# A change to a kernel

A Trainium2 kernel in raw Bass. Each change is traced through the code before it is run; then its result is given, and at the end why.

## The inputs

From the reference program:

~~~python
kernel_name = 'mk_sandwich_d2_jaxref_r8_c45b1c'
~~~

The reference program's inputs, by name, type and shape:

~~~text
L0_attn_X: float32 [2, 1024, 256]
L0_attn_Wq: float32 [256, 256]
L0_attn_bq: float32 [256]
L0_attn_Wk: float32 [256, 256]
L0_attn_bk: float32 [256]
L0_attn_Wv: float32 [256, 256]
L0_attn_bv: float32 [256]
L0_attn_Wo: float32 [256, 256]
L0_attn_bo: float32 [256]
L0_ffn_w_gate: int8 [256, 1024]
L0_ffn_w_up: int8 [256, 1024]
L0_ffn_w_down: int8 [1024, 256]
L0_ffn_s_gate: float32 [1024]
L0_ffn_s_up: float32 [1024]
L0_ffn_s_down: float32 [256]
L1_attn_W: float32 [256, 768]
L1_attn_b: float32 [768]
L1_ffn_w1: float32 [1024, 256]
L1_ffn_b1: float32 [1024]
L1_ffn_w2: float32 [256, 1024]
L1_ffn_b2: float32 [256]
~~~

## The kernel

This version passes the check below. Parts that the changes do not touch are left out, as marked.

~~~python
from contextlib import ExitStack
import numpy as np
from concourse import mybir
F32 = mybir.dt.float32
F16 = mybir.dt.float16
BF16 = mybir.dt.bfloat16
I8 = mybir.dt.int8
ALU = mybir.AluOpType
ACT = mybir.ActivationFunctionType
AX_X = mybir.AxisListType.X
P = 128
HEADS = 16
QUAD = 4
BANK = 512
EPS = 1e-5
QUANT_EPS = 1e-8
XS = 16.0
WS = 64.0
QS = 16.0
FS = 1.0 / 16.0
BIG = 3.0e38
TWICE_QQ = float(np.array([QS * QS] * 2, np.float16).view(np.float32)[0])
class Tally:
    def __init__(self, sem, step=1):
        self.sem, self.step, self.count, self.value = sem, step, 0, {}
    def mark(self, *key):
        self.count += self.step
        self.value[key] = self.count
def sandwich(nc, x_in, wq, wk, wv, wo, bqk, bv, bo, wg, wu, wd, sg, su, sd, w2, b2qkv, w1t, b1, w2t, b2, out):
    B, S, D = x_in.shape
    TOK = B * S
    NT = TOK // P
    CH = BANK
    TC = CH // P
    NC = TOK // CH
    CB = S // CH
    KC = D // P
    DH = D // HEADS
    INTER = 4 * wg.shape[1]
    FB = INTER // P
    NQ = HEADS // QUAD
    NQUADS = B * NQ
    KT = S // P
    NST = 3
    assert D == KC * P and DH * 8 == P and QUAD * 32 == P and CB == 2 and NC == 4
    whole = ExitStack()
    with whole:
        def sem(name):
            return whole.enter_context(nc.semaphore(name))
        def sb(stack, name, shape, dt):
            return stack.enter_context(nc.sbuf_tensor(name, shape, dt))
        def pb(stack, name, shape, dt):
            return stack.enter_context(nc.psum_tensor(name, shape, dt))
# ... lines 54 to 75 left out
        minus_half = sb(whole, "minus_half", [P, 8], F32)
        xn = sb(whole, "xn", [P, 2, TC, D], F32)
# ... lines 78 to 80 left out
        stats_x = sb(whole, "stats_x", [P, TC, 6], F32)
        mv_o = sb(whole, "mv_o", [P, TC, 2], F32)
        rstd_o = sb(whole, "rstd_o", [P, TC], F32)
        mv_x = sb(whole, "mv_x", [P, TC, 2], F32)
        rstd_x = sb(whole, "rstd_x", [P, TC], F32)
        scratch = nc.dram_tensor("qk_scratch", [HEADS, 4 * DH, TOK], F16, kind="Internal")
        den_scr = nc.dram_tensor("den_scratch", [NQUADS, QUAD, S], F32, kind="Internal")
        rec_scr = nc.dram_tensor("rec_scratch", [NQUADS, QUAD, S], F32, kind="Internal")
# ... lines 89 to 108 left out
        step_sem = {"dve": dve_step, "pool": pool_step, "act": act_step}
        def then(engine, name, instruction):
            steps[name] += 1
            instruction.then_inc(step_sem[name], 1)
            engine.wait_ge(step_sem[name], steps[name])
        def ln_rows(dve, mv, stats, tiles):
            for i, t in enumerate(tiles):
                last = nc.vector.bn_stats(stats[:, i, :], t)
            then(dve, "dve", last)
            for i in range(len(tiles)):
                last = nc.vector.bn_aggr(mv[:, i, :], stats[:, i, :])
            return last
        life = ExitStack()
        VW = DH + 1
        assert (NQUADS - 1) % NST == 1
        LOADS = (((0, slice(0, 2 * DH)), (2 * DH, slice(0, DH))),
                 ((0, slice(2 * DH, 3 * DH)), (DH, slice(2 * DH, 4 * DH))))
        QK_ROWS, ROWS = 3 * DH, 3 * DH + 2
        HALF = P // 2
# ... lines 128 to 188 left out
        QC, NPROBS = CH // 2, 6
        CQ = S // QC
# ... lines 191 to 197 left out
        KINDS = [([(t, 0, 4)], (slice(t, t + 1), 0)) for t in range(TC, KT)]
# ... lines 199 to 201 left out
        DIAGONAL = len(KINDS) - 2
        PAIRS = [(pair, kind) for pair in range(2) for kind in range(len(KINDS))]
        MAXES = 2 * len(PAIRS)
        assert sum(n for k in KINDS for _, _, n in k[0]) == KT * (KT + 1) // 2
        UNITS = [(c, j) for c in range(CQ) for j in range(QC // P * (c + 1))]
        NU = len(UNITS)
        DIAGS = [u for u, (c, j) in enumerate(UNITS) if j >= QC // P * c]
        ENDS = [u for u, (c, j) in enumerate(UNITS) if c % 2 and j == QC // P * (c + 1) - 1]
        JOBS = [("q", 2, 3), ("v", 2, 1), ("q", 3, 0), ("q", 3, 1), ("v", 3, 0), ("q", 3, 2), ("q", 3, 3), ("v", 3, 1)]
        PIECES_AT = {job: (4 * n + 4, 4 * n + 6) for n, job in enumerate(JOBS)}
        ROUND = "PVPSSVPSPSVPVPSSVPVSPSVSPVSPVVSPSVPSVSPVSPVSPVVSSPVPVSPVVS"
        assert [ROUND.count(kind) for kind in "SPV"] == [NU, len(PAIRS), NU]
        LEAD = 6
        LAG = 4
        MAX_AT = 16
        SPLIT_AT = min(u for u in DIAGS if u >= MAX_AT)
# ... lines 218 to 237 left out
        def width(u):
            c, j = UNITS[u]
            first = max(QC * c, P * j)
            return first, QC * (c + 1) - first
        def scores_at(u, slot):
            w = width(u)[1]
            return ps_s[:, slot, :, 0:2 * w].rearrange("p h (a n) -> p a h n", a=2)
        def max_slot(i, n):
            return (i * (MAXES + 1) + n) % 3
# ... lines 247 to 249 left out
        NH, NA = 6, 4
        xt_hi = sb(ph, "xt_hi2", [P, 2, KC, CH], F16)
        xt_lo = sb(ph, "xt_lo2", [P, 2, KC, CH], F16)
# ... lines 253 to 267 left out
        ps_blk = [ps[:, 2 * i:2 * i + 2, :] for i in range(2)]
        ORDER = []
        for word in (
                "WO:0.0 WO:0.1 WO:0.2 WO:0.3 STAT0:0 ADD0:0 LNS1:0 LNN1:0 TURN1:0 LOW1:0 GU:0.0 GU:0.1 WO:1.0 WO:1.1 "
                "RECIP:7 GU:0.2 WO:1.2 STAT0:1 WO:1.3 GU:0.3 NORM:7 GU:0.4 ADD0:1 LNS1:1 GU:0.5 GU:0.6 GU:0.7 TURN1:1 "
                "WO:2.0 LNN1:1 LOW1:1 WO:2.1 WO:2.2 GU:1.0 GU:1.1 WO:2.3 GU:1.2 DOWN1:0.0 STAT0:2 DOWN1:0.1 DOWN1:0.2 "
                "DOWN1:0.3 WO:3.0 ADD0:2 LNS1:2 GU:1.3 SCALE1:0 LNN1:2 STAT1:0 GU:1.4 ADD1:0 WO:3.1 WO:3.2 GU:1.5 STAT0:3 "
                "WO:3.3 TURN1:2 GU:1.6 LOW1:2 GU:1.7 GU:2.0 GU:2.1 GU:2.2 ADD0:3 GU:2.3 DOWN1:1.0 DOWN1:1.1 GU:2.4 LNS1:3 "
                "LNN1:3 DOWN1:1.2 GU:2.5 LNS2:0 TURN1:3 GU:2.6 GU:2.7 LOW1:3 DOWN1:1.3 GU:3.0 SCALE1:1 LNN2:0 STAT1:1 "
                "GU:3.1 GU:3.2 TURN2:0 ADD1:1 GU:3.3 GU:3.4 GU:3.5 DOWN1:2.0 GU:3.6 LNS2:1 DOWN1:2.1 GU:3.7 DOWN1:2.2 "
                "DOWN1:2.3 LOW2:0 DOWN1:3.0 DOWN1:3.1 SCALE1:2 STAT1:2 ADD1:2 LNN2:1 LNS2:2 SCALE1:3 DOWN1:3.2 STAT1:3 "
                "QKV:0.0 LOW2:1 DOWN1:3.3 TURN2:1 KV:0 QKV:0.1 QKV:0.2 QKV:1.0 LNN2:2 ADD1:3 QKV:1.1 QKV:1.2 TURN2:2 "
                "LNS2:3 QKV:2.0 BACK:0 TURN2:3 KV:1 QKV:2.1 LOW2:2 LNN2:3 FACTOR:0 QKV:2.2 STAT2:0 LOW2:3 QKV:3.0 ADD2:0 "
                "KV:2 LNS3:0 STAT2:1 BACK:1 LNN3:0 ADD2:1 QKV:3.1 QKV:3.2 KV:3 LOW3:0 FACTOR:1 TURN3:0 LNS3:1 UP:0.0 "
                "STAT2:2 BACK:2 UP:0.1 UP:0.2 LNN3:1 ADD2:2 LNS3:2 LOW3:1 TURN3:1 UP:0.3 BACK:3 STAT2:3 UP:1.0 LNN3:2 "
                "UP:1.1 ADD2:3 UP:1.2 LNS3:3 TURN3:2 UP:1.3 DOWN3:0.0 DOWN3:0.1 DOWN3:0.2 LOW3:2 LNN3:3 STAT3:0 UP:2.0 "
                "DOWN3:0.3 UP:2.1 TURN3:3 ADD3:0 UP:2.2 UP:2.3 DOWN3:1.0 DOWN3:1.1 DOWN3:1.2 UP:3.0 DOWN3:1.3 UP:3.1 "
                "LOW3:3 DOWN3:2.0 STAT3:1 UP:3.2 UP:3.3 DOWN3:2.1 ADD3:1 DOWN3:2.2 DOWN3:2.3 DOWN3:3.0 STAT3:2 DOWN3:3.1 "
                "DOWN3:3.2 STAT3:3.0 DOWN3:3.3 ADD3:2 STAT3:3.1 STAT3:3.2 ADD3:3.0 ADD3:3.1 ADD3:3.2 ").split():
            kind, at = word.split(":")
            ORDER.append((kind, *(int(n) for n in at.split("."))))
        LAST = NU * (NQUADS - 1)
        EARLY_TILE = {LAST - LAG + i: i for i in range(TC)}
        EARLY_TURN = LAST + 16
        FIRST, LATE = ORDER[:TC + 6], ORDER[TC + 6:]
        assert FIRST[0][0] == "WO" and FIRST[-2][0] == "TURN1"
        SLOTTED = ("WO", "TURN1", "DOWN1", "TURN2", "BACK", "TURN3", "DOWN3")
        TILED = ("WO", "DOWN1", "DOWN3")
# ... lines 296 to 298 left out
        NPAIR = {"GU": FB, "QKV": 3, "UP": FB // 2}
        BLOCKED = [s for s in ORDER if s[0] in NPAIR]
        pair_use = {s: n for n, s in enumerate(BLOCKED)}
        def numbered(*kinds):
            return {s: n for n, s in enumerate(s for s in ORDER if s[0].rstrip("0123") in kinds)}
        PARTS = (slice(0, 2), slice(2, 3), slice(3, 4))
        outs, lns, turns = numbered("STAT"), numbered("LNN"), numbered("TURN")
        adds = {("STAT" + s[0][-1], *s[1:]): n + 1 for s, n in numbered("ADD").items()}
        def part_of(s):
            return slice(0, TC) if len(s) == 2 else PARTS[s[2]]
        LATE_ADDS = [s for s in ORDER if s[0] == "ADD3" and s[1] >= NC // 2]
        scaled = {("STAT3", *s[1:]): n + 1 for n, s in enumerate(LATE_ADDS)}
        def moments(s):
            return (stats_o, mv_o, rstd_o) if len(s) == 2 else (stats_l, mv_l, rstd_l)
        def scaled_in(s):
            return y if len(s) == 2 else y_l
        HIDDEN = [(s[0], s[1], f) for s in BLOCKED if s[0] != "QKV"
# ... lines 316 to 318 left out
        BEFORE = {"LNS1": "STAT0", "LNS2": "STAT1", "LNS3": "STAT2", "GU": "TURN1", "QKV": "TURN2", "UP": "TURN3",
                  "STAT0": "WO", "STAT1": "DOWN1", "STAT2": "BACK", "STAT3": "DOWN3", "DOWN1": "GU", "DOWN3": "UP"}
        slot_free = sem("slot_free")
        x_final = sem("x_final")
        used = {n: s for s, n in slot_use.items()}
        freed, last_reads = {}, 0
# ... lines 325 to 345 left out
        GATED = with_lag("GU", 1)
        HIGH = with_lag("GU", 1)
        LOW = with_lag("GU", 4) | with_lag("UP", 2)
        xn_turned = [filled[t] for t in turns]
        def high_half(engine, m):
            n = hiddens[HIDDEN[m][0:2]]
            engine.wait_ge(h32_done, m + 1)
            if n >= 2 and HIDDEN[m][2] == 0:
                engine.wait_ge(slot_made, down_made[n - 2])
            nc.scalar.activation(h_hi[:, n % 2, HIDDEN[m][2], :], h32[:, m % NH, :], ACT.Copy).then_inc(hi_done, 1)
        slot_made = sem("slot_made")
        pair_made = sem("pair_made")
        out_stats = sem("out_stats")
        out_rstd = sem("out_rstd")
        x_stats = sem("x_stats")
        x_rstd = sem("x_rstd")
        xn_ready = sem("xn_ready")
        turn_hi = sem("turn_hi")
        silu_done = sem("silu_done")
        h32_done = sem("h32_done")
        hi_done = sem("hi_done")
        lo_done = sem("lo_done")
# ... lines 368 to 386 left out
        def slot_index(n):
            return 0 if n < 2 else n % 2
        def slot_of(s):
            return ps_slot[slot_index(slot_use[s[0:2]])]
        def tile_of(source, i):
            if source == ("DOWN3", NC - 1) and i == TC - 1:
                return ps[:, 0, 0:D]
            return slot_of(source)[:, i * D:(i + 1) * D]
        def pair_of(key):
            return ps_blk[pair_use[key] % 2]
        with nc.Block() as block:
            @block.sync
            def _(sp):
# ... lines 400 to 416 left out
                def max_rows(i):
                    sp.wait_ge(max_split, i + 1)
                    for r in range(2):
                        sp.dma_start(q_st[i % NST][QK_ROWS + r:P:HALF].rearrange("f p (t n) -> f (p t) n", n=P),
                                     max_hl[:, i % 2, r, :]).then_inc(max_rows_in[i % 2], 16)
                def store_den(i):
                    sp.wait_ge(o_copied, CB * (i + 1))
                    sp.dma_start(den_scr[i], o_sb[DH:P:32, i % 2, :]).then_inc(den_out, 16)
                def load_den(i):
                    sp.wait_ge(den_out, 16 * (i + 1))
                    sp.dma_start(den[:, i % 2, :], den_scr[i].rearrange("h (a b) -> (h a) b", b=32)).then_inc(den_in, 16)
                def spread_den(i):
                    sp.wait_ge(rec_done, i + 1)
                    sp.dma_start(rec_scr[i].rearrange("h (a b) -> (h a) b", b=32), den[:, i % 2, :]).then_inc(rec_out, 16)
                    sp.wait_ge(rec_out, 16 * (i + 1))
                    if i >= 2:
                        sp.wait_ge(attn_done, i - 1)
                    for h in range(QUAD):
                        sp.dma_start(rec_b[32 * h:32 * h + 32, i % 2, :],
                                     rec_scr[i, h, :].partition_broadcast(32)).then_inc(rec_in[i % 2], 16)
                def gather(i):
                    sp.wait_ge(attn_done, i + 1)
                    b, g = divmod(i, NQ)
                    for h in range(QUAD):
                        k, row = divmod((QUAD * g + h) * DH, P)
                        sp.dma_start(attn[row:row + DH, k, b * S:(b + 1) * S], o_sb[32 * h:32 * h + DH, i % 2, :])\
                            .then_inc(attn_in[i % 2], 16)
                def load_x(c):
                    src = x_in.rearrange("b (n p) d -> p (b n) d", p=P)[:, TC * c:TC * (c + 1), :]
                    sp.dma_start(x[:, TC * c:TC * (c + 1), :], src).then_inc(x_loaded[c], 16)
                def store_qk(c, blocks):
                    for u in blocks:
                        m = u // 2
                        heads = scratch[m * P // DH:(m + 1) * P // DH, :, c * CH:(c + 1) * CH]
                        for a, made in ((2 * (u % 2), qk_hi), (2 * (u % 2) + 1, qk_lo)):
                            sp.wait_ge(made, 4 * c + u + 1)
                            sp.dma_start(heads[:, a * DH:(a + 1) * DH, :], qk16[:, c % 2, a, m, :]).then_inc(qk_stored[c][m], 16)
# ... lines 454 to 498 left out
                for s in ORDER:
                    if s[0] == "ADD3":
                        n += 1
                        sp.wait_ge(x_final, adds[("STAT3", *s[1:])])
                        tiles = slice(TC * s[1] + part_of(s).start, TC * s[1] + part_of(s).stop)
                        dst = out.rearrange("b (n p) d -> p (b n) d", p=P)[:, tiles, :]
                        sp.dma_start(dst, x[:, tiles, :]).then_inc(stored, 16)
                sp.wait_ge(stored, 16 * n)
            @block.tensor
            def _(pe):
                def take_slot(s):
                    n = slot_use[s[0:2]]
                    if n == 0:
                        pe.wait_ge(max_out, NQUADS)
                        pe.wait_ge(max_read, NQUADS * MAXES)
                    elif n == 3:
                        pe.wait_ge(o_copied, CB * NQUADS)
                    else:
                        pe.wait_ge(*freed[used[n - 1 if n <= 2 else n - 2]])
                    return slot_of(s)
                def take_pair(key):
                    if pair_use[key] >= 2:
                        pe.wait_ge(*pair_freed[pair_use[key] - 2])
                    elif pair_use[key] == 0:
                        pe.wait_ge(exp_done, NU * NQUADS)
                    return pair_of(key)
                def blocks(s, halves):
                    par = turns[(BEFORE[s[0]], s[1])] % 2
                    ps = take_pair(s)
                    for i, (terms, col) in enumerate(halves):
                        cols = slice(col * P, (col + 1) * P)
                        jobs = [(w, r, k) for k in range(KC) for w, r in terms]
                        for j, (w, r, k) in enumerate(jobs):
                            last = nc.tensor.matmul(ps[:, i, :], w[:, k, cols], r[:, par, k, :],
                                                    start=j == 0, stop=j == len(jobs) - 1)
                    last.then_inc(pair_made, 1)
                def project(s):
# ... lines 536 to 548 left out
                    if i == TC - 1:
                        last.then_inc(slot_made, 1)
                def stage(s):
                    kind, c = s[0:2]
                    if kind == "WO":
                        project(s)
                    elif kind.startswith("TURN"):
                        ps = take_slot(s)
                        pe.wait_ge(xn_ready, turns[s] + 1)
                        for i in range(TC):
                            for k in range(KC):
                                last = nc.tensor.transpose(ps[:, k * CH + i * P:k * CH + (i + 1) * P],
                                                           xn[:, turns[s] % 2, i, k * P:(k + 1) * P], ident[:])
                        last.then_inc(slot_made, 1)
                    elif kind in ("GU", "UP", "QKV"):
                        f = s[2]
                        if f == 0:
                            pe.wait_ge(*freed[(BEFORE[kind], c)])
                        if kind == "GU":
                            blocks(s, [([(w, xt_hi), (w, xt_lo)], f) for w in (wg16, wu16)])
                        elif kind == "UP":
# ... lines 570 to 572 left out
                    elif kind in ("DOWN1", "DOWN3"):
# ... lines 574 to 589 left out
                        if i == TC - 1:
                            last.then_inc(slot_made, 1)
                    elif kind == "BACK":
                        ps = take_slot(s)
                        pe.wait_ge(q_scaled, c + 1)
                        for i in range(TC):
                            for k in range(KC):
                                last = nc.tensor.transpose(ps[:, i * D + k * P:i * D + (k + 1) * P],
                                                           qt[:, k, (TC * c + i) * P:(TC * c + i + 1) * P], ident[:])
                        last.then_inc(slot_made, 1)
                def masks(out, half):
                    rows = slice(half * HALF, (half + 1) * HALF)
                    at = half * HALF
                    lower, upper = out[:], out.rearrange("p (b n) -> p b n", n=P)[:, :, HALF:]
                    return ((lower, pick[rows, HALF:HALF + P], behind[rows, :, at:at + P]),
                            (upper, pick[rows, 0:P], behind[rows, :, at:at + HALF]))
# ... lines 606 to 639 left out
                def turn_max(i):
                    pe.wait_ge(max_full, i + 1)
                    nc.tensor.transpose(ps_m[0:QUAD * KT, max_slot(i, MAXES), 0:P],
                                        rowmax[:, i % 2].rearrange("p h t -> p (h t)"), ident[:]).then_inc(max_turned, 1)
# ... lines 644 to 683 left out
                def pieces(stop):
                    start, stop = issued[0], min(stop, NQUADS * MAXES)
                    issued[0] = max(start, stop)
                    for m in range(start, stop, 2):
                        i, k = divmod(m, MAXES)
                        piece_pair(i, k)
                        if k == 0 and i:
                            turn_max(i - 1)
                    if start < NQUADS * MAXES <= stop:
                        turn_max(NQUADS - 1)
                def turn(c):
                    pe.wait_ge(xn_done, c + 1)
                    pe.wait_ge(consts, 3)
                    if c >= 1:
                        pe.wait_ge(xt_lo_done, c)
                    for i in range(TC):
                        for k in range(KC):
                            last = nc.tensor.transpose(ps_t[:, k, i * P:(i + 1) * P], xn[:, c % 2, i, k * P:(k + 1) * P],
                                                       ident[:])
                    last.then_inc(turned, 1)
# ... lines 704 to 752 left out
                def multiply(n):
                    product(*divmod(n, NU))
                    if n in EARLY_TILE:
                        stage(FIRST[EARLY_TILE[n]])
                    elif n == EARLY_TURN - LAG:
                        stage(FIRST[-2])
# ... lines 759 to 773 left out
            def _(act):
                sc = 1.0 / (XS * WS)
                def stage(s):
                    kind, c = s[0:2]
                    if kind.startswith("TURN"):
                        act.wait_ge(slot_made, filled[s])
                        if turns[s] >= 2:
                            before = max(n for b, n in pair_use.items() if turns[(BEFORE[b[0]], b[1])] == turns[s] - 2)
                            act.wait_ge(pair_made, before + 1)
                        nc.scalar.activation(xt_hi[:, turns[s] % 2].rearrange("p k n -> p (k n)"), slot_of(s),
                                             ACT.Copy).then_inc(turn_hi, 1)
                    elif kind == "GU":
                        f, m = s[2], hidden[s]
                        if m == 0:
# ... lines 788 to 792 left out
                        nc.scalar.activation(act_out[:, m % NA, :], pair_of(s)[:, 0, :], ACT.Silu,
                                             scale=sg_sb[:, f:f + 1]).then_inc(silu_done, 1)
                    elif kind == "UP":
                        act.wait_ge(pair_made, pair_use[s] + 1)
                        for f in (2 * s[2], 2 * s[2] + 1):
# ... lines 798 to 800 left out
                            nc.scalar.activation(h32[:, m % NH, :], src, ACT.Gelu,
                                                 bias=b1_sb[:, f:f + 1], scale=1.0 / XS).then_inc(h32_done, 1)
                            if f == 0:
                                act.wait_ge(slot_made, down_made[n - 2])
                            nc.scalar.activation(h_hi[:, n % 2, f, :], src, ACT.Gelu,
                                                 bias=b1_sb[:, f:f + 1], scale=1.0 / XS).then_inc(hi_done, 1)
                    elif kind == "QKV" and s[2] < 2:
                        f = s[2]
# ... lines 809 to 820 left out
                                act.wait_ge(q_done, 4 * c + 2 * f + i)
                            nc.scalar.activation(sq_junk[:], src, ACT.Square, bias=bias, scale=sc,
                                                 accum_out=sums[:, f, i, c:c + 1]).then_inc(q_done, 1)
                    elif s in LATE_ADDS:
                        stat = ("STAT3", *s[1:])
                        rstd = moments(s)[2]
                        act.wait_ge(out_rstd, outs[stat] + 1)
                        if len(s) == 2:
                            act.wait_ge(x_final, adds[("STAT3", c - 1)])
                        for i in range(part_of(s).start, part_of(s).stop):
                            last = nc.scalar.activation(scaled_in(s)[:, i, :], tile_of(("DOWN3", c), i), ACT.Copy,
# ... lines 832 to 836 left out
                def scale_max(i):
                    act.wait_ge(max_turned, i + 1)
                    if i:
                        act.wait_ge(max_split, i)
                    nc.scalar.activation(max_scaled[:], ps_m[0:QUAD * KT, max_slot(i, MAXES), 0:P], ACT.Copy,
                                         scale=-1.0 / (QS * QS)).then_inc(max_out, 1)
                def copy_out(n):
                    i, c = divmod(n, CB)
                    act.wait_ge(pv_done, i * NU + ENDS[c] + 1)
                    if i >= 2 and c == 0:
                        act.wait_ge(attn_in[i % 2], 16 * QUAD * (i // 2))
                    nc.scalar.activation(o_sb[:, i % 2, c * CH:(c + 1) * CH], ps_o, ACT.Copy).then_inc(o_copied, 1)
                for n, w in enumerate((wq, wk, wv)):
                    act.dma_start(w0f[:, :, n * D:(n + 1) * D], w.rearrange("(k p) n -> p k n", p=P)).then_inc(qkv_w_loaded, 16)
                act.dma_start(bqk_sb[:], bqk).then_inc(bqk_loaded, 16)
                act.dma_start(bv_b[:], bv.partition_broadcast(P)).then_inc(bqk_loaded, 16)
                act.wait_ge(qkv_w_loaded, 48)
                nc.scalar.activation(w0_hi[:], w0f, ACT.Copy, scale=WS).then_inc(w0_hi_done, 1)
                def high(c):
                    act.wait_ge(turned, c + 1)
                    if c >= 2:
                        act.wait_ge(v_made, 2 * (c - 1))
                        act.wait_ge(qk_made, 4 * (c - 1))
                    nc.scalar.activation(xt_hi0[:, c % 2], ps_t, ACT.Copy).then_inc(xt_hi_done, 1)
                def weight_sum(i):
                    act.wait_ge(tern_loaded, 32)
                    then(act, "act", nc.scalar.activation(below[:], w12f[:, i, :], ACT.Abs, accum_out=wsum[:, i:i + 1]))
                def widen(n, dst):
                    act.wait_ge(i8_loaded, 48)
                    nc.scalar.activation(dst[:].rearrange("p a b -> p (a b)"), i8[:, n, :], ACT.Copy).then_inc(i8_cast, 1)
# ... lines 867 to 923 left out
            def _(pool):
                def rstd(var, dst, scale, done):
                    then(pool, "pool", nc.gpsimd.tensor_scalar(dst, var, EPS, None, ALU.add))
                    last = nc.gpsimd.tensor_tensor(dst, dst, minus_half[:, 0:dst.shape[1]], ALU.pow)
                    if scale != 1.0:
                        then(pool, "pool", last)
                        last = nc.gpsimd.tensor_scalar(dst, dst, scale, None, ALU.mult)
                    last.then_inc(done, 1)
                def stage(s):
# ... lines 933 to 935 left out
                    elif kind.startswith("STAT"):
# ... lines 937 to 940 left out
                        if kind != "STAT3" or s in scaled:
                            pool.wait_ge(out_rstd, outs[s] + 1)
                            tiles = slice(TC * c + part.start, TC * c + part.stop)
                            then(pool, "pool", nc.gpsimd.tensor_tensor(owes[:, part], mv[:, part, 0], dst[:, part], ALU.mult))
                            nc.gpsimd.tensor_tensor(owed[:, tiles], owed[:, tiles], owes[:, part], ALU.add).then_inc(owed_done, 1)
                            pool.wait_ge(owed_done, 3 * NC + scaled[s] if s in scaled else outs[s] + 1)
                    elif kind.startswith("LNS"):
                        pool.wait_ge(x_stats, lns[("LNN" + kind[-1], c)] + 1)
                        rstd(mv_x[:, :, 1], rstd_x[:], XS, x_rstd)
                    elif kind == "FACTOR":
                        b = c
                        pool.wait_ge(q_done, 4 * CB * (b + 1))
# ... lines 953 to 962 left out
                        then(pool, "pool", nc.gpsimd.tensor_tensor(t[:, 3], t[:, 3], t[:, 2], ALU.add))
                        nc.gpsimd.tensor_tensor(t[:, 3], t[:, 3], t[:, 1], ALU.mult).then_inc(factor_done, 1)
                    for m in LOW.get(s, ()):
                        n, f = hiddens[HIDDEN[m][0:2]], HIDDEN[m][2]
                        pool.wait_ge(hi_done, m + 1)
                        if n >= 2 and f == 0:
                            pool.wait_ge(slot_made, down_made[n - 2])
                        nc.gpsimd.tensor_tensor(h_lo[:, n % 2, f, :], h32[:, m % NH, :], h_hi[:, n % 2, f, :],
                                                ALU.subtract).then_inc(lo_done, 1)
                def normalise(i):
                    pool.wait_ge(rec_in[i % 2], 16 * QUAD * (i // 2 + 1))
                    pool.wait_ge(o_copied, CB * (i + 1))
                    nc.gpsimd.tensor_tensor(o_sb[:, i % 2, :], o_sb[:, i % 2, :], rec_b[:, i % 2, :], ALU.mult).then_inc(attn_done, 1)
                then(pool, "pool", nc.gpsimd.memset(ident[:], 0.0))
                nc.gpsimd.affine_select(out=ident[:], in_=ident[:], compare_op=ALU.not_equal, fill=1.0,
                                        base=0, pattern=[[-1, P]], channel_multiplier=1).then_inc(consts, 1)
                nc.gpsimd.memset(minus_half[:], -0.5).then_inc(consts, 1)
                nc.gpsimd.memset(ones[:], 1.0).then_inc(consts, 1)
                pool.wait_ge(consts, 3)
# ... lines 982 to 988 left out
                def rstd_of(c):
                    pool.wait_ge(stats_done, c + 1)
                    if c >= 2:
                        pool.wait_ge(xn_done, c - 1)
                    r = rstd0[:, c % 2, :]
                    then(pool, "pool", nc.gpsimd.tensor_scalar(r, mv0[:, c % 2, :, 1], EPS, None, ALU.add))
                    then(pool, "pool", nc.gpsimd.tensor_tensor(r, r, minus_half[:, 0:TC], ALU.pow))
                    nc.gpsimd.tensor_scalar(r, r, XS, None, ALU.mult).then_inc(rstd_done, 1)
# ... lines 997 to 1010 left out
                def bias_parts(n, b):
                    rest = below[:, 0:4 * D].bitcast(F32).rearrange("p (n d) -> p n d", n=2)
                    then(pool, "pool", nc.gpsimd.tensor_copy(bias3[:, n, :], b[:]))
                    then(pool, "pool", nc.gpsimd.tensor_tensor(rest[:, n, :], b[:], bias3[:, n, :], ALU.subtract))
                    then(pool, "pool", nc.gpsimd.tensor_copy(bias3[32:64, n, :], rest[32:64, n, :]))
                    then(pool, "pool", nc.gpsimd.tensor_copy(bias3[64:96, n, :], rest[64:96, n, :]))
                    then(pool, "pool", nc.gpsimd.tensor_tensor(rest[64:96, n, :], rest[64:96, n, :], bias3[64:96, n, :],
                                                               ALU.subtract))
                    nc.gpsimd.tensor_copy(bias3[64:96, n, :], rest[64:96, n, :]).then_inc(bias_made, 1)
                    pool.wait_ge(bias_made, n + 1)
# ... lines 1021 to 1044 left out
                def split_max(i):
                    pool.wait_ge(max_out, i + 1)
                    if i >= 2:
                        pool.wait_ge(max_rows_in[i % 2], 32 * (i // 2))
                    hi, lo = max_hl[:, i % 2, 0, :], max_hl[:, i % 2, 1, :]
                    then(pool, "pool", nc.gpsimd.tensor_copy(hi, max_scaled[:]))
                    nc.gpsimd.tensor_tensor(lo, max_scaled[:], hi, ALU.subtract).then_inc(max_split, 1)
                    pool.wait_ge(max_split, i + 1)
# ... lines 1053 to 1074 left out
            def _(dve):
                def stage(s):
# ... lines 1077 to 1087 left out
                    elif kind.startswith("STAT"):
# ... lines 1089 to 1099 left out
                        if kind == "STAT1":
                            dve.wait_ge(*freed[source])
                            src = [y[:, i, :] for i in range(TC)]
                        ln_rows(dve, mv[:, part], stats[:, part], src)\
                            .then_inc(out_stats, 1)
                    elif kind.startswith("ADD"):
# ... lines 1106 to 1111 left out
                        if kind == "ADD3":
# ... lines 1113 to 1115 left out
                            else:
                                for i in range(TC):
                                    last = nc.vector.tensor_scalar(y[:, i, :], src[:, i, :], mv_o[:, i, 0:1], rstd_o[:, i:i + 1],
                                                                   ALU.subtract, ALU.mult)
                                last.then_inc(slot_free, 1)
                                dve.wait_ge(*freed[source])
                                dve.wait_ge(owed_done, 3 * NC)
                            for i in range(part.start, part.stop):
# ... lines 1124 to 1131 left out
                                                                      ALU.mult, ALU.add)
                            last.then_inc(x_final, 1)
                    elif kind.startswith("LNS"):
                        dve.wait_ge(x_final, adds[(BEFORE[kind], c)])
                        ln_rows(dve, mv_x, stats_x, [x[:, t, :] for t in tiles]).then_inc(x_stats, 1)
                    elif kind.startswith("LNN"):
                        dve.wait_ge(x_rstd, lns[s] + 1)
                        dve.wait_ge(x_stats, lns[s] + 1)
                        if lns[s] >= 2:
                            dve.wait_ge(slot_made, xn_turned[lns[s] - 2])
                        for i, t in enumerate(tiles):
                            last = nc.vector.tensor_scalar(xn[:, lns[s] % 2, i, :], x[:, t, :], mv_x[:, i, 0:1],
                                                           rstd_x[:, i:i + 1], ALU.subtract, ALU.mult)
                        last.then_inc(xn_ready, 1)
                    elif kind.startswith("LOW"):
                        turn = ("TURN" + kind[-1], c)
                        dve.wait_ge(turn_hi, turns[turn] + 1)
                        par = turns[turn] % 2
                        nc.vector.tensor_tensor(xt_lo[:, par].rearrange("p k n -> p (k n)"), slot_of(turn),
                                                xt_hi[:, par].rearrange("p k n -> p (k n)"), ALU.subtract).then_inc(slot_free, 1)
                    elif kind == "KV":
                        v_blocks = ("QKV", c, 2)
                        dve.wait_ge(pair_made, pair_use[v_blocks] + 1)
                        for i in range(2):
# ... lines 1156 to 1158 left out
                            nc.vector.tensor_tensor_reduce(kv_junk[:], pair_of(v_blocks)[:, i, :], kt32[:, i, :], 1.0 / (XS * WS), 0.0,
                                                           ALU.mult, ALU.add, sums[:, 3, i, c:c + 1]).then_inc(kv_done, 1)
                    elif kind == "FACTOR":
                        dve.wait_ge(factor_done, c + 1)
# ... lines 1163 to 1167 left out
                    for m in GATED.get(s, ()):
# ... lines 1169 to 1174 left out
                        nc.vector.scalar_tensor_tensor(h32[:, m % NH, :], pair_of(HIDDEN[m])[:, 1, :], su_sb[:, f:f + 1],
                                                       act_out[:, m % NA, :], ALU.mult, ALU.mult).then_inc(h32_done, 1)
                def maxima(i, n):
                    pair, kind = PAIRS[n // 2]
                    h, (blocks, (tiles, slot)) = 2 * (n % 2) + pair, KINDS[kind]
                    dve.wait_ge(max_made, i * MAXES + n + 1)
                    if i == 0 and n == 0:
                        dve.wait_ge(masks_made, 1)
                    dst = parts[:, i % 2, h, tiles, slot]
                    src = ps_m[:, max_slot(i, n), :].rearrange("p (a k) -> p a k", a=dst.shape[1])
                    nc.vector.tensor_reduce(dst, src, axis=AX_X, op=ALU.max).then_inc(max_read, 1)
                def finish_max(i):
                    dve.wait_ge(max_read, MAXES * (i + 1))
                    if i >= 2:
                        dve.wait_ge(max_turned, i - 1)
                    nc.vector.tensor_reduce(rowmax[:, i % 2], parts[:, i % 2], axis=AX_X, op=ALU.max).then_inc(max_full, 1)
                def reciprocals(i):
                    dve.wait_ge(den_in, 16 * (i + 1))
                    nc.vector.reciprocal(den[:, i % 2, :], den[:, i % 2, :]).then_inc(rec_done, 1)
                def ternary(n):
                    if n == 0:
                        dve.wait_ge(tern_loaded, 32)
                        dve.wait_ge(thr_made, 1)
                        dve.wait_ge(act_step, 2)
                        dve.wait_ge(bias_made, 2)
                    then(dve, "dve", nc.vector.tensor_scalar(below[:], w12f[:, n, :], thr[:, 1, n:n + 1], None, ALU.is_lt))
                    then(dve, "dve", nc.vector.scalar_tensor_tensor(
                        (w1_16, w2_16)[n][:].rearrange("p a b -> p (a b)"), w12f[:, n, :], thr[:, 0, n:n + 1], below[:],
                        ALU.is_gt, ALU.subtract))
                def ln(c):
                    dve.wait_ge(x_loaded[c], 16)
                    if c >= 2:
                        dve.wait_ge(rstd_done, c - 1)
                        dve.wait_ge(stats_done, c)
                    ln_rows(dve, mv0[:, c % 2], stats0, [x[:, TC * c + i, :] for i in range(TC)]).then_inc(stats_done, 1)
                def normalise(c):
                    dve.wait_ge(rstd_done, c + 1)
                    dve.wait_ge(stats_done, c + 1)
                    if c >= 2:
                        dve.wait_ge(turned, c - 1)
                    for i in range(TC):
                        last = nc.vector.tensor_scalar(xn[:, c % 2, i, :], x[:, TC * c + i, :], mv0[:, c % 2, i, 0:1],
                                                       rstd0[:, c % 2, i:i + 1], ALU.subtract, ALU.mult)
                    last.then_inc(xn_done, 1)
                def low(c):
                    dve.wait_ge(xt_hi_done, c + 1)
                    if c >= 2:
                        dve.wait_ge(v_made, 2 * (c - 1))
                        dve.wait_ge(qk_made, 4 * (c - 1))
                    nc.vector.tensor_tensor(xt_lo0[:, c % 2], ps_t, xt_hi0[:, c % 2], ALU.subtract).then_inc(xt_lo_done, 1)
                def copy_v(c, half):
                    dve.wait_ge(v_made, 2 * c + half + 1)
                    if c == 0:
                        dve.wait_ge(bqk_loaded, 32)
                    for i in range(2):
                        last = nc.vector.scalar_tensor_tensor(
                            v_aug[:, TC * c + 2 * half + i, 0:HEADS * VW].rearrange("p (h e) -> p h e", e=VW)[:, :, 0:DH],
                            ps_v[:, i, :].rearrange("p (h d) -> p h d", d=DH),
                            1.0 / (XS * WS), bv_b[:].rearrange("p (h d) -> p h d", d=DH), ALU.mult, ALU.add)
                    last.then_inc(v_done, 1)
# ... lines 1235 to 1274 left out
def kernel(**inputs):
# ... lines 1276 to 1280 left out
    def columns(v):
        return np.ascontiguousarray(v.reshape(-1, 128).T)
    def words(v):
        return np.ascontiguousarray(v).view(np.int32)
# ... lines 1285 to 1296 left out
    for name, v in arrays.items():
        v = np.ascontiguousarray(v)
        fed[f"in_{name}"] = v
        args.append(nc.dram_tensor(f"in_{name}", list(v.shape), mb.dt.from_np(v.dtype), kind="ExternalInput").ap())
    shape = a["L0_attn_X"].shape
    out = nc.dram_tensor("out_x", list(shape), mb.dt.float32, kind="ExternalOutput").ap()
# ... lines 1303 to 1305 left out
~~~

## The check

Each version is built for the chip and then run in the instruction-level simulator with its race detector on. The run must end, and the outputs must be finite and agree with the reference within bounds. A version can fail by a data race, a semaphore race, a deadlock, NaN or inf, wrong values, a read of memory that it has not written, or a refusal by the build. The simulator fills memory that was never written with NaN and refuses most reads of bytes that still belong to an earlier tile. The race detector takes semaphore waits and drains, with what follows from them, as order. Queue order serves between TensorE's matmuls and transposes, except in the row-tile case below; on another engine it does not order a compute instruction's write after an earlier compute instruction's read, whatever the distance. It also counts as data races, when nothing orders them, two engines on one PSUM bank and 32-partition quadrant, reads included; two matmuls from different row tiles of one tiling mode into one bank and quadrant; and two Pool instructions in which different Q7 cores both read or both write the same 16 partitions, the cores being counted from each operand's start partition. A wait on an engine's compute instruction covers its earlier compute instructions. Most reads of SBUF or PSUM bytes last written under another tensor's name are refused, padding included.

## Change 1, to the kernel above

~~~diff
--- before.py
+++ after.py
@@ -81,8 +81,10 @@
         stats_x = sb(whole, "stats_x", [P, TC, 6], F32)
         mv_o = sb(whole, "mv_o", [P, TC, 2], F32)
         rstd_o = sb(whole, "rstd_o", [P, TC], F32)
-        mv_x = sb(whole, "mv_x", [P, TC, 2], F32)
-        rstd_x = sb(whole, "rstd_x", [P, TC], F32)
+        mv_x = sb(whole, "mv_x", [P, 2, TC, 2], F32)
+        minus_mean = sb(whole, "minus_mean", [P, 2, TC], F32)
+        rstd_x = sb(whole, "rstd_x", [P, 2, TC], F32)
+        shift_x = sb(whole, "shift_x", [P, 2, TC], F32)
         scratch = nc.dram_tensor("qk_scratch", [HEADS, 4 * DH, TOK], F16, kind="Internal")
         den_scr = nc.dram_tensor("den_scratch", [NQUADS, QUAD, S], F32, kind="Internal")
         rec_scr = nc.dram_tensor("rec_scratch", [NQUADS, QUAD, S], F32, kind="Internal")
@@ -288,7 +290,7 @@
             ORDER.append((kind, *(int(n) for n in at.split("."))))
         LAST = NU * (NQUADS - 1)
         EARLY_TILE = {LAST - LAG + i: i for i in range(TC)}
-        EARLY_TURN = LAST + 16
+        EARLY_TURN = LAST + 17
         FIRST, LATE = ORDER[:TC + 6], ORDER[TC + 6:]
         assert FIRST[0][0] == "WO" and FIRST[-2][0] == "TURN1"
         SLOTTED = ("WO", "TURN1", "DOWN1", "TURN2", "BACK", "TURN3", "DOWN3")
@@ -303,6 +305,7 @@
             return {s: n for n, s in enumerate(s for s in ORDER if s[0].rstrip("0123") in kinds)}
         PARTS = (slice(0, 2), slice(2, 3), slice(3, 4))
         outs, lns, turns = numbered("STAT"), numbered("LNN"), numbered("TURN")
+        BY_VECTOR = [("LNN1", 0)]
         adds = {("STAT" + s[0][-1], *s[1:]): n + 1 for s, n in numbered("ADD").items()}
         def part_of(s):
             return slice(0, TC) if len(s) == 2 else PARTS[s[2]]
@@ -359,8 +362,11 @@
         out_rstd = sem("out_rstd")
         x_stats = sem("x_stats")
         x_rstd = sem("x_rstd")
+        x_shift = sem("x_shift")
+        means_turned = sem("means_turned")
         xn_ready = sem("xn_ready")
         turn_hi = sem("turn_hi")
+        turn_lo = sem("turn_lo")
         silu_done = sem("silu_done")
         h32_done = sem("h32_done")
         hi_done = sem("hi_done")
@@ -523,12 +529,17 @@
                         pe.wait_ge(exp_done, NU * NQUADS)
                     return pair_of(key)
                 def blocks(s, halves):
-                    par = turns[(BEFORE[s[0]], s[1])] % 2
+                    turn = BEFORE[s[0]], s[1]
+                    par = turns[turn] % 2
                     ps = take_pair(s)
                     for i, (terms, col) in enumerate(halves):
                         cols = slice(col * P, (col + 1) * P)
                         jobs = [(w, r, k) for k in range(KC) for w, r in terms]
                         for j, (w, r, k) in enumerate(jobs):
+                            if s[2] == 0 and i == 0 and r is xt_hi and (j == 0 or jobs[j - 1][2] != k):
+                                pe.wait_ge(turn_hi, KC * turns[turn] + k + 1)
+                            elif s[2] == 0 and i == 0 and r is xt_lo:
+                                pe.wait_ge(*((turn_lo, turns[turn] + 1) if k == 0 else freed[turn]))
                             last = nc.tensor.matmul(ps[:, i, :], w[:, k, cols], r[:, par, k, :],
                                                     start=j == 0, stop=j == len(jobs) - 1)
                     last.then_inc(pair_made, 1)
@@ -562,8 +573,6 @@
                         last.then_inc(slot_made, 1)
                     elif kind in ("GU", "UP", "QKV"):
                         f = s[2]
-                        if f == 0:
-                            pe.wait_ge(*freed[(BEFORE[kind], c)])
                         if kind == "GU":
                             blocks(s, [([(w, xt_hi), (w, xt_lo)], f) for w in (wg16, wu16)])
                         elif kind == "UP":
@@ -780,8 +789,9 @@
                         if turns[s] >= 2:
                             before = max(n for b, n in pair_use.items() if turns[(BEFORE[b[0]], b[1])] == turns[s] - 2)
                             act.wait_ge(pair_made, before + 1)
-                        nc.scalar.activation(xt_hi[:, turns[s] % 2].rearrange("p k n -> p (k n)"), slot_of(s),
-                                             ACT.Copy).then_inc(turn_hi, 1)
+                        for k in range(KC):
+                            nc.scalar.activation(xt_hi[:, turns[s] % 2, k, :], slot_of(s)[:, k * CH:(k + 1) * CH],
+                                                 ACT.Copy).then_inc(turn_hi, 1)
                     elif kind == "GU":
                         f, m = s[2], hidden[s]
                         if m == 0:
@@ -821,6 +831,15 @@
                                 act.wait_ge(q_done, 4 * c + 2 * f + i)
                             nc.scalar.activation(sq_junk[:], src, ACT.Square, bias=bias, scale=sc,
                                                  accum_out=sums[:, f, i, c:c + 1]).then_inc(q_done, 1)
+                    elif kind.startswith("LNN") and s not in BY_VECTOR:
+                        n = lns[s]
+                        act.wait_ge(x_shift, n + 1)
+                        if n >= 2:
+                            act.wait_ge(slot_made, xn_turned[n - 2])
+                        for i in range(TC):
+                            last = nc.scalar.activation(xn[:, n % 2, i, :], x[:, TC * c + i, :], ACT.Identity,
+                                                        bias=shift_x[:, n % 2, i:i + 1], scale=rstd_x[:, n % 2, i:i + 1])
+                        last.then_inc(xn_ready, 1)
                     elif s in LATE_ADDS:
                         stat = ("STAT3", *s[1:])
                         rstd = moments(s)[2]
@@ -945,8 +964,16 @@
                             nc.gpsimd.tensor_tensor(owed[:, tiles], owed[:, tiles], owes[:, part], ALU.add).then_inc(owed_done, 1)
                             pool.wait_ge(owed_done, 3 * NC + scaled[s] if s in scaled else outs[s] + 1)
                     elif kind.startswith("LNS"):
-                        pool.wait_ge(x_stats, lns[("LNN" + kind[-1], c)] + 1)
-                        rstd(mv_x[:, :, 1], rstd_x[:], XS, x_rstd)
+                        n = lns[("LNN" + kind[-1], c)]
+                        pool.wait_ge(x_stats, n + 1)
+                        if n >= 2:
+                            pool.wait_ge(xn_ready, n - 1)
+                        r = rstd_x[:, n % 2]
+                        then(pool, "pool", nc.gpsimd.tensor_scalar(r, mv_x[:, n % 2, :, 1], XS ** -2, EPS * XS ** -2, ALU.mult, ALU.add))
+                        nc.gpsimd.tensor_tensor(r, r, minus_half[:, 0:TC], ALU.pow).then_inc(x_rstd, 1)
+                        pool.wait_ge(x_rstd, n + 1)
+                        pool.wait_ge(means_turned, n + 1)
+                        nc.gpsimd.tensor_tensor(shift_x[:, n % 2], minus_mean[:, n % 2], r, ALU.mult).then_inc(x_shift, 1)
                     elif kind == "FACTOR":
                         b = c
                         pool.wait_ge(q_done, 4 * CB * (b + 1))
@@ -1132,23 +1159,31 @@
                                                                       ALU.mult, ALU.add)
                             last.then_inc(x_final, 1)
                     elif kind.startswith("LNS"):
+                        n = lns[("LNN" + kind[-1], c)]
                         dve.wait_ge(x_final, adds[(BEFORE[kind], c)])
-                        ln_rows(dve, mv_x, stats_x, [x[:, t, :] for t in tiles]).then_inc(x_stats, 1)
-                    elif kind.startswith("LNN"):
-                        dve.wait_ge(x_rstd, lns[s] + 1)
-                        dve.wait_ge(x_stats, lns[s] + 1)
-                        if lns[s] >= 2:
-                            dve.wait_ge(slot_made, xn_turned[lns[s] - 2])
+                        if n >= 2:
+                            dve.wait_ge(x_shift, n - 1)
+                        ln_rows(dve, mv_x[:, n % 2], stats_x, [x[:, t, :] for t in tiles]).then_inc(x_stats, 1)
+                        dve.wait_ge(x_stats, n + 1)
+                        nc.vector.tensor_scalar(minus_mean[:, n % 2], mv_x[:, n % 2, :, 0], -1.0, None, ALU.mult)\
+                            .then_inc(means_turned, 1)
+                    elif s in BY_VECTOR:
+                        n = lns[s]
+                        dve.wait_ge(x_rstd, n + 1)
+                        dve.wait_ge(x_stats, n + 1)
+                        if n >= 2:
+                            dve.wait_ge(slot_made, xn_turned[n - 2])
                         for i, t in enumerate(tiles):
-                            last = nc.vector.tensor_scalar(xn[:, lns[s] % 2, i, :], x[:, t, :], mv_x[:, i, 0:1],
-                                                           rstd_x[:, i:i + 1], ALU.subtract, ALU.mult)
+                            last = nc.vector.tensor_scalar(xn[:, n % 2, i, :], x[:, t, :], mv_x[:, n % 2, i, 0:1],
+                                                           rstd_x[:, n % 2, i:i + 1], ALU.subtract, ALU.mult)
                         last.then_inc(xn_ready, 1)
                     elif kind.startswith("LOW"):
                         turn = ("TURN" + kind[-1], c)
-                        dve.wait_ge(turn_hi, turns[turn] + 1)
                         par = turns[turn] % 2
-                        nc.vector.tensor_tensor(xt_lo[:, par].rearrange("p k n -> p (k n)"), slot_of(turn),
-                                                xt_hi[:, par].rearrange("p k n -> p (k n)"), ALU.subtract).then_inc(slot_free, 1)
+                        for k in range(KC):
+                            dve.wait_ge(turn_hi, KC * turns[turn] + k + 1)
+                            nc.vector.tensor_tensor(xt_lo[:, par, k, :], slot_of(turn)[:, k * CH:(k + 1) * CH], xt_hi[:, par, k, :],
+                                                    ALU.subtract).then_inc(slot_free if k == KC - 1 else turn_lo, 1)
                     elif kind == "KV":
                         v_blocks = ("QKV", c, 2)
                         dve.wait_ge(pair_made, pair_use[v_blocks] + 1)
~~~

### Trace

1. Hunks in order.
 - mv_x and rstd_x gain a parity axis; minus_mean and shift_x are new, [P, 2, TC] F32.
 - EARLY_TURN goes from LAST + 16 to LAST + 17.
 - BY_VECTOR = [("LNN1", 0)].
 - New semaphores x_shift, means_turned, turn_lo.
 - PE `blocks`: waits on turn_hi, turn_lo and freed inside the first block; the `f == 0` wait on freed is removed.
 - ACT TURN: one copy per k, each raising turn_hi.
 - ACT: a new LNN branch, Identity with bias shift_x and scale rstd_x, raising xn_ready.
 - Pool LNS: rstd rewritten, then shift_x.
 - DVE LNS adds minus_mean; DVE LNN is kept for BY_VECTOR only; LOW is split per k.

2. Sizes. DH = 16, so D = 256 and KC = 2. CH = 512, TC = 4, NC = 4, S = 1024, KT = 8, NQUADS = 8. UNITS holds 2+4+6+8 = 20, so NU = 20 and LAST = 140. The new tensors add 32+32+16+32 = 112 bytes per partition, which is small.

3. EARLY_TURN is now 157, and PE stages TURN1:0 at n = 153. Does n reach that? `multiply(n)` runs over unit numbers up to 159, so yes. The PE side shifts by the same one unit through `EARLY_TURN - LAG`. TURN1:0 needs slot use 1, hence freed[WO:0], and xn_ready 1, both produced by earlier FIRST stages. Other uses of the constant are left out; nothing printed goes past 159.

4. ACT TURN and LOW counts. Turn t raises turn_hi to 2t+1 after k = 0 and 2t+2 after k = 1. DVE LOW waits `KC * turns[turn] + k + 1`: 1 and 2 for t = 0, 11 and 12 for t = 5, 23 and 24 for t = 11. These agree. LOW k = 0 raises turn_lo to t+1, and k = 1 raises slot_free once, as before. LOW stages appear in ORDER in the order of the turns (1:0-3, 2:0-3, 3:0-3), so the counts belong to the right turn.

5. Can ACT and DVE now meet in one PSUM bank? The slice `k * CH:(k + 1) * CH` of F32 is 2 KiB, which the Trainium skill's PSUM page gives as one bank. DVE reads bank k only after ACT's copy of bank k has completed. ACT in bank 1 beside DVE in bank 0 is a pair of different banks. The slot is released by the k = 1 subtraction, which covers the k = 0 one and, through turn_hi, both ACT reads.

6. PE `blocks`, GU:0.0, i = 0. The jobs are (w, xt_hi, 0), (w, xt_lo, 0), (w, xt_hi, 1), (w, xt_lo, 1). The waits are turn_hi 1, turn_lo 1, turn_hi 2, freed[TURN1:0]. Each comes before the matmul that reads that half. The half i = 1 and blocks f >= 1 follow on PE with all four waits passed. The term lists of UP and QKV are left out; with both operands in the first half the same code places all four waits. ORDER puts the zero block of each chunk first.

7. Overwriting xt_hi and xt_lo. Before its first k copy ACT still waits on pair_made for the last block of turn t-2. LOW takes that order through turn_hi. The removed PE wait has its replacement at k = 1, so no later block runs ahead of it. `take_pair` now comes before the freed wait, but it waits only for a pair used earlier or, for the first pair, for the last `exp_done`, which PE's last product has already waited for, so it forms no cycle.

8. LayerNorm statistics on DVE, index n. LNS order equals LNN order, so n = 0..11. For n = 2, DVE waits x_shift >= 1, then writes stats_x, then mv_x[:, 0]. Does bn_stats overwrite stats_x while the previous bn_aggr reads it? The new `dve.wait_ge(x_stats, n + 1)` closes that in the preceding LNS. Does bn_aggr at n = 2 overwrite mv_x[:, 0] while LNN1:0's own tensor_scalar still reads it? Queue order would not serve, but `then(dve, "dve", last)` inside ln_rows waits on a later DVE instruction, which covers LNN1:0.

9. minus_mean reads mv_x after the x_stats wait. It overwrites parity n%2 after x_shift >= n-1, meaning Pool's multiplication for n-2 is done. That Pool instruction waited means_turned n-1, so the DVE read of the old mv_x and Pool's variance read are also behind it.

10. Pool LNS. At n = 0 and n = 1 both parities receive their first write. At n = 2 Pool waits xn_ready >= 1, so DVE's LNN1:0 has read rstd_x[:, 0]; at n = 5 it waits xn_ready >= 4, so LNN 3 on ACT has read rstd_x[:, 1] and shift_x[:, 1]. Inside, `then` orders the addition before pow, `x_rstd, n + 1` orders pow before the product, and means_turned orders minus_mean. All operands are in SBUF and start at partition 0, so each Q7 core stays on its own partitions.

11. Values. (var/256 + EPS/256)^-0.5 = 16 (var + EPS)^-0.5, the old scale XS. shift = -mean * r, and the Trainium skill's ScalarE page gives ACTIVATE as func(scale * in + bias). That yields (x - mean) * r. Scale and bias are [P, 1] SBUF operands, which that page allows. Identity is an fp32 affine here, so only rounding differs.

12. xn_ready now has two producers: DVE for n = 0, ACT for n >= 1. Can ACT's first increment reach PE's wait for 1? ACT LNN1:1 waits x_shift >= 2. That follows x_stats 2 from LNS1:1 on DVE, whose bn_aggr comes after a step wait covering LNN1:0 and its increment. So the increments are ordered, and each count names one instruction.

13. ACT writing xn. At n = 1 it writes xn[:, 1], last read by PE `turn(3)`; ACT's `high(3)` waited turned >= 4, which covers it. At n >= 2 it waits slot_made for TURN n-2. PE reads it only after xn_ready n+1.

14. ACT reading x, newly beside DVE's writes. The read follows x_final through DVE LNS and x_shift. The next write of chunk 1 is ADD1:1. It depends on DOWN1:1, hence GU and TURN1:1, hence xn_ready 2. ADD2 stands behind BACK, QKV and TURN2 likewise, and ADD3 behind DOWN3, UP and TURN3. Each is ordered after ACT's read.

15. Waiting cycles. ACT LNN n needs LNS n and TURN n-2; Pool LNS n needs LNN n-2; DVE LNS n needs Pool LNS n-2. Check in ORDER: LNN2:2 (6) stands after TURN2:0 and LNS2:2; LNS3:0 (8) after LNN2:2; LNN3:3 (11) after TURN3:1. All point backwards. The GU lags are 1 for DVE and ACT and 4 for Pool, so ACT's high halves come before Pool's need of them.

16. Does DVE lose an order that its removed LNN waits gave? The printed accesses have their own: x_stats in LNS, x_final, turn_hi in LOW, owed_done in ADD3. Part of STAT and ADD is left out. ORDER already contains `STAT1:0 ... STAT0:3` with no LNN between, so moments reuse cannot have rested on LNN there.

17. Forecast: nothing printed leads to a fault. The riskiest new access is ACT's read of x and rstd_x against their next writers; it is closed by PE's wait on xn_ready before TURN and by Pool's `pool.wait_ge(xn_ready, n - 1)`. The two-producer xn_ready is closed by x_shift. A pass is expected, with the left-out stage lines as the remaining doubt.

Verdict before the run: it passes the check (chance of passing: 86 in 100).

### Result

The version deadlocked.

~~~text
DeadlockException: Deadlock detected!
simulate(): machine quiescent with 34 timeline(s) still parked — deadlock:
  core 0 I-3556: parked on SemWait { wait: SyncWait { sync_type: semaphore, id: 186, ant_name: Some("xn_ready"), wait_mode: sem_ge_imm, wait_value: Some(2), wait_reg: None }, receive_overhead_ns: 29 }
  core 0 I-383: parked on SemWait { wait: SyncWait { sync_type: semaphore, id: 177, ant_name: Some("x_final"), wait_mode: sem_ge_imm, wait_value: Some(13), wait_reg: None }, receive_overhead_ns: 0 }
  core 0 I-5557: parked on SemWait { wait: SyncWait { sync_type: semaphore, id: 178, ant_name: Some("slot_made"), wait_mode: sem_ge_imm, wait_value: Some(4), wait_reg: None }, receive_overhead_ns: 8 }
[cut]
~~~

## Trying a fix

The message, cut after three of 34 timelines, shows waits for `xn_ready` 2, `x_final` 13 and `slot_made` 4. PE's TURN1:1 needs the first. The output store for ADD3:0 needs the second and is a mere follower. The third is likely ACT's TURN1:1, whose slot is the fourth filled. ORDER puts TURN1:1 before LNN1:1. That was harmless while DVE normalised; the new ACT branch for LNN places the producer of `xn_ready` 2 behind ACT's wait for PE's transpose, a cycle step 15 missed. TURN2:3 before LNN2:3 repeats it. Each LNN word must precede its TURN. Extending BY_VECTOR would undo part of the move, and DVE's LNN2:3 increment would be unordered against ACT's LNN2:2. Moving the two words alters ACT's sequence only.

~~~diff
--- before.py
+++ after.py
@@ -272,6 +272,6 @@
         for word in (
                 "WO:0.0 WO:0.1 WO:0.2 WO:0.3 STAT0:0 ADD0:0 LNS1:0 LNN1:0 TURN1:0 LOW1:0 GU:0.0 GU:0.1 WO:1.0 WO:1.1 "
-                "RECIP:7 GU:0.2 WO:1.2 STAT0:1 WO:1.3 GU:0.3 NORM:7 GU:0.4 ADD0:1 LNS1:1 GU:0.5 GU:0.6 GU:0.7 TURN1:1 "
-                "WO:2.0 LNN1:1 LOW1:1 WO:2.1 WO:2.2 GU:1.0 GU:1.1 WO:2.3 GU:1.2 DOWN1:0.0 STAT0:2 DOWN1:0.1 DOWN1:0.2 "
+                "RECIP:7 GU:0.2 WO:1.2 STAT0:1 WO:1.3 GU:0.3 NORM:7 GU:0.4 ADD0:1 LNS1:1 GU:0.5 GU:0.6 GU:0.7 LNN1:1 TURN1:1 "
+                "WO:2.0 LOW1:1 WO:2.1 WO:2.2 GU:1.0 GU:1.1 WO:2.3 GU:1.2 DOWN1:0.0 STAT0:2 DOWN1:0.1 DOWN1:0.2 "
                 "DOWN1:0.3 WO:3.0 ADD0:2 LNS1:2 GU:1.3 SCALE1:0 LNN1:2 STAT1:0 GU:1.4 ADD1:0 WO:3.1 WO:3.2 GU:1.5 STAT0:3 "
                 "WO:3.3 TURN1:2 GU:1.6 LOW1:2 GU:1.7 GU:2.0 GU:2.1 GU:2.2 ADD0:3 GU:2.3 DOWN1:1.0 DOWN1:1.1 GU:2.4 LNS1:3 "
@@ -280,5 +280,5 @@
                 "DOWN1:2.3 LOW2:0 DOWN1:3.0 DOWN1:3.1 SCALE1:2 STAT1:2 ADD1:2 LNN2:1 LNS2:2 SCALE1:3 DOWN1:3.2 STAT1:3 "
                 "QKV:0.0 LOW2:1 DOWN1:3.3 TURN2:1 KV:0 QKV:0.1 QKV:0.2 QKV:1.0 LNN2:2 ADD1:3 QKV:1.1 QKV:1.2 TURN2:2 "
-                "LNS2:3 QKV:2.0 BACK:0 TURN2:3 KV:1 QKV:2.1 LOW2:2 LNN2:3 FACTOR:0 QKV:2.2 STAT2:0 LOW2:3 QKV:3.0 ADD2:0 "
+                "LNS2:3 QKV:2.0 BACK:0 LNN2:3 TURN2:3 KV:1 QKV:2.1 LOW2:2 FACTOR:0 QKV:2.2 STAT2:0 LOW2:3 QKV:3.0 ADD2:0 "
                 "KV:2 LNS3:0 STAT2:1 BACK:1 LNN3:0 ADD2:1 QKV:3.1 QKV:3.2 KV:3 LOW3:0 FACTOR:1 TURN3:0 LNS3:1 UP:0.0 "
                 "STAT2:2 BACK:2 UP:0.1 UP:0.2 LNN3:1 ADD2:2 LNS3:2 LOW3:1 TURN3:1 UP:0.3 BACK:3 STAT2:3 UP:1.0 LNN3:2 "
~~~

With both words moved, every LNN stands before its TURN, so ACT raises `xn_ready` before it waits for the transpose. LNS1:1 and LNS2:3 still come earlier, and LNN2:3 needs only TURN2:1's slot. The numbering of `lns` and the ten FIRST words stay the same. The remaining risk is a race that the deadlock hid, such as a STAT or ADD order in left-out lines that rested on DVE's removed LNN waits. A pass is likelier than not. Chance of passing: 82 in 100.

The patched version passed the check.

The run confirms the two moves together, on the simulator and not on a chip; neither was run alone. The patch cures the cycle and gives up no part of the change. The owner of `slot_made` 4, and that ACT takes its stages in the order of the words, rest on left-out lines. "would be unordered" is false: LOW2:2, ahead of LNN2:3 on DVE, waits for TURN2:2, hence LNN2:2. "needs only" omits `x_shift` 8.

## Why change 1 failed

The Trainium skill's PSUM page calls ScalarE's queue strict FIFO, so an ACT instruction behind a wait cannot satisfy it. ACT's TURN waits for PE's transpose, which waits for LNN, so on ACT each LNN must precede its TURN. A chip would therefore hang too (not run).

The trace in hindsight. Step 15 went wrong. It listed "ACT LNN n needs LNS n and TURN n-2", compared LNN2:2, LNS3:0 and LNN3:3 with their predecessors, and closed with "All point backwards". The new edge was not tested: LNN n before TURN n on ACT, for all eleven moved stages. The printed words show two that fail, and the patched version reorders both.

Step 13 had the relation in hand with "PE reads it only after xn_ready n+1", and step 14 leaned on "TURN1:1, hence xn_ready 2" without asking whether ACT could reach that increment. Step 12 dealt with the order of the two producers' increments, not with whether the second can happen. Step 17's pass fell with step 15.

To carry over. When a stage moves to another engine's in-order queue, take every wait already on that queue, follow it through the other engines back to its producer, and check for each index that the moved stage is not queued behind a wait that needs it. Check likewise that no wait of the moved stage needs an instruction queued behind it.
